# A change to a kernel

A Trainium2 kernel in raw Bass. Each change is traced through the code before it is run; then its result is given, and at the end why.

## The inputs

The reference program's inputs, by name, type and shape:

~~~text
L0_attn_x: float32 [4, 512, 256]
L0_attn_Wqkv: float32 [256, 768]
L0_attn_bqkv: float32 [768]
L0_attn_Wout: float32 [256, 256]
L0_attn_bout: float32 [256]
L0_ffn_gate_w: float32 [8, 256]
L0_ffn_gate_b: float32 [8]
L0_ffn_w1: float32 [8, 512, 256]
L0_ffn_b1: float32 [8, 512]
L0_ffn_w2: float32 [8, 256, 256]
L0_ffn_b2: float32 [8, 256]
L1_attn_Wq: float32 [256, 256]
L1_attn_bq: float32 [256]
L1_attn_Wk: float32 [128, 256]
L1_attn_bk: float32 [128]
L1_attn_Wv: float32 [128, 256]
L1_attn_bv: float32 [128]
L1_attn_Wo: float32 [256, 256]
L1_attn_bo: float32 [256]
L1_attn_rand_matrix: float32 [8, 16]
L1_ffn_W1: float32 [1024, 256]
L1_ffn_W2: float32 [256, 1024]
L1_ffn_W3: float32 [1024, 256]
~~~

## The kernel

This version passes the check below. Parts that the changes do not touch are left out, as marked.

~~~python
from contextlib import ExitStack
import numpy as np
import concourse.bass as bass
from concourse import mybir
ALU = mybir.AluOpType
ACT = mybir.ActivationFunctionType
F32 = mybir.dt.float32
F32R = mybir.dt.float32r
F16 = mybir.dt.float16
U32 = mybir.dt.uint32
I32 = mybir.dt.int32
AX_X = mybir.AxisListType.X
P = 128
BATCH, SEQ, D = 4, 512, 256
TOKENS = BATCH * SEQ
TILES = TOKENS // P
BATCH_P = P // BATCH
BT = SEQ // P
KC = D // P
EPS = 1e-5
E, I = 8, 256
# ... lines 22 to 24 left out
H, HD = 16, 16
HALF = HD // 2
HKV = 8
MASK = -10000.0
SK = 64
NB = 2 * -(-((2 * TOKENS + E * (P - 1)) // P) // 2)
# ... lines 31 to 40 left out
def f32(ap):
    return ap.bitcast(F32)
# ... lines 43 to 61 left out
class Norm:
    def __init__(self, nc, sem, g, tag, slots, rows=None):
        self.nc, self.g, self.slots, self.rows = nc, g, slots, rows
# ... lines 65 to 70 left out
        self.turned = s("turned")
# ... lines 72 to 99 left out
    def stats_of_tile(self, b, i, x_block):
        self.nc.vector.bn_stats(self.g.bn6[:, self.slot(b), i, :], x_block(i)).then_inc(self.stats_done, 1)
# ... lines 102 to 107 left out
    def normalise_tiles(self, b, tiles, x_block):
        nc, g, q = self.nc, self.g, self.slot(b)
        for i in tiles:
            last = nc.vector.tensor_scalar(self.xn()[:, q, i, :], x_block(i), g.bn2[:, q, i, 0:1],
                                           g.rstd[:, q, i:i + 1], ALU.subtract, ALU.mult)
        return last
    def rstd(self, pool, b):
        nc, g, q = self.nc, self.g, self.slot(b)
        pool.wait_ge(self.var_done, b + 1)
        nc.gpsimd.tensor_tensor(g.var_eps[:, q, :], g.bn2[:, q, :, 1], g.eps[:, 0:BT], ALU.add) \
            .then_inc(self.eps_done, 1)
        pool.wait_ge(self.eps_done, b + 1)
        nc.gpsimd.tensor_tensor(g.rstd[:, q, :], g.var_eps[:, q, :], g.neg_half[:, 0:BT], ALU.pow) \
            .then_inc(self.rstd_done, 1)
    def rstd_and_shift(self, pool, b, minus_mean, shift, shift_done):
        nc, g, q = self.nc, self.g, self.slot(b)
        pool.wait_ge(self.var_done, b + 1)
        nc.gpsimd.tensor_tensor(g.var_eps[:, q, :], g.bn2[:, q, :, 1], g.eps[:, 0:BT], ALU.add) \
            .then_inc(self.eps_done, 1)
        nc.gpsimd.tensor_scalar(minus_mean[:, q, :], g.bn2[:, q, :, 0], -1.0, None, ALU.mult)
        pool.wait_ge(self.eps_done, b + 1)
        nc.gpsimd.tensor_tensor(g.rstd[:, q, :], g.var_eps[:, q, :], g.neg_half[:, 0:BT], ALU.pow) \
            .then_inc(self.rstd_done, 1)
# ... lines 131 to 139 stand in the diff
        last.then_inc(self.xn_done, 1)
    def normalise(self, dve, b, x_block):
        nc, g, q = self.nc, self.g, self.slot(b)
        dve.wait_ge(self.rstd_done, b + 1)
        if not isinstance(b, int) or b >= self.slots:
            dve.wait_ge(self.turned, b - self.slots + 1)
        for i in range(BT):
            last = nc.vector.tensor_scalar(self.xn()[:, q, i, :], x_block(i), g.bn2[:, q, i, 0:1],
                                           g.rstd[:, q, i:i + 1], ALU.subtract, ALU.mult)
        last.then_inc(self.xn_done, 1)
    def turn(self, pe, b, banks, taken=None):
        nc, g, q = self.nc, self.g, self.slot(b)
        pe.wait_ge(self.xn_done, b + 1)
        if not isinstance(b, int) or b >= self.slots:
            pe.wait_ge(taken or self.lo_done, b - self.slots + 1)
        for k in range(KC):
            for i in range(BT):
                last = nc.tensor.transpose(g.ps[:, banks + k, i * P:(i + 1) * P],
                                           self.xn()[:, q, i, k * P:(k + 1) * P], g.ident[:, :])
        last.then_inc(self.turned, 1)
    def high(self, act, b, banks, xt_hi):
        act.wait_ge(self.turned, b + 1)
        self.nc.scalar.activation(xt_hi, self.g.ps[:, banks:banks + KC, :], ACT.Copy) \
            .then_inc(self.hi_done, 1)
    def low(self, dve, b, banks, xt_hi, xt_lo):
        dve.wait_ge(self.hi_done, b + 1)
        self.nc.vector.tensor_tensor(xt_lo, self.g.ps[:, banks:banks + KC, :], f32(xt_hi),
                                     ALU.subtract).then_inc(self.lo_done, 1)
class Choice:
    def __init__(self, nc, sem, g, norm, xt_of, banks):
        self.nc, self.g, self.norm, self.xt_of, self.banks = nc, g, norm, xt_of, banks
# ... lines 171 to 202 left out
def program(nc, ins, out):
    with ExitStack() as ctx:
        sb = lambda n, shape, dt=F32: ctx.enter_context(nc.sbuf_tensor(n, shape, dt))
        sem = lambda n: ctx.enter_context(nc.semaphore(n))
        g = Shared()
        g.ps = ctx.enter_context(nc.psum_tensor("ps", [P, 8, 512], F32))
        g.x = sb("x", [P, TILES, D])
        g.turned_dram = [nc.dram_tensor(f"x_turned{n}", (TOKENS, D), F32, kind="Internal").ap() for n in range(2)]
        g.ident = sb("ident", [P, P])
        g.neg_half = sb("neg_half", [P, 64])
# ... lines 213 to 216 left out
        g.rstd = sb("rstd", [P, BATCH, BT])
        g.ones = sb("ones", [P, P], F32R)
        g.strict = sb("strict", [P, P], F32R)
        g.column = sb("column", [P, P])
        g.ahead = sb("ahead", [P, P])
# ... lines 222 to 225 left out
        g.row = sb("row", [P, 1])
# ... lines 227 to 231 left out
        g.logits = sb("logits", [P, TILES, E])
# ... lines 233 to 255 left out
        ahead = lambda n, q, shape: nc.alloc_sbuf_tensor_at(f"{n}{q % 2}", shape, F32R, offset=nc.sbuf_top - (q + 1) * one)
# ... lines 257 to 267 left out
        ctx.enter_context(nc.sbuf_tensor("w_space", [P, one], F32, side="right"))
# ... lines 269 to 277 left out
        f.head_ones = sb("head_ones", [P, P // HD])
        f.rand_blocks = sb("rand_blocks", [P, 2, P // HD * HALF])
        f.norm = Norm(nc, sem, g, "fea_norm", 2)
# ... lines 281 to 300 left out
class Region:
    def __init__(self, nc, ctx, name, size):
# ... lines 303 to 305 left out
        ctx.enter_context(nc.sbuf_tensor(name, [P, size // 4], F32))
# ... lines 307 to 312 left out
        self.at = self.base
def constants(nc, pool, g, done):
# ... lines 315 to 324 left out
    nc.gpsimd.iota(g.ahead[:, :], [[1, P]], base=0, channel_multiplier=-1, **exact).then_inc(done, 1)
    pool.wait_ge(done, 1)
    nc.gpsimd.tensor_scalar(g.strict[:, :], g.ahead[:, :], 0.0, None, ALU.is_gt)
    nc.gpsimd.tensor_scalar(g.minus_low[:, :], g.row[:, :], float(LO_ROW), -1.0, ALU.is_ge, ALU.mult).then_inc(done, 1)
    pool.wait_ge(done, 2)
    nc.gpsimd.tensor_scalar(g.row_e[:, :], g.minus_low[:, :], float(LO_ROW), None, ALU.mult).then_inc(done, 1)
    pool.wait_ge(done, 3)
    nc.gpsimd.tensor_tensor(g.row_e[:, :], g.row_e[:, :], g.row[:, :], ALU.add).then_inc(done, 1)
# ... lines 333 to 339 left out
        last = nc.vector.scalar_tensor_tensor(out=g.x[:, t, :], in0=f.back[:, b % 3, r, i, :],
                                              scalar=g.route[:, r, t:t + 1], in1=g.x[:, t, :],
                                              op0=ALU.mult, op1=ALU.add)
    last.then_inc(f.combined, 1)
def experts_stage(nc, g, ins, which, x_dram, f):
    with ExitStack() as ctx:
        tag = f"moe{which}"
        sb = lambda n, shape, dt=F32: ctx.enter_context(nc.sbuf_tensor(f"{tag}_{n}", shape, dt))
        sem = Semaphores(nc, ctx, tag)
# ... lines 349 to 351 left out
        if which == 0:
            minus_mean = sb("minus_mean", [P, 2, BT])
            shift = sb("shift", [P, 2, BT])
# ... lines 355 to 400 left out
        ahead = narrow("ahead", [P, E, TILES])
# ... lines 402 to 424 left out
        if which == 0:
            shift_done = sem("shift_done")
# ... lines 427 to 443 left out
            norm = Norm(nc, sem, g, "norm", BATCH)
            choice = Choice(nc, sem, g, norm, lambda b: xt[b // 2][:, b % 2, :, :], BATCH)
        split = lambda t, name: [(t[0][:, k, :], t[1][:, k, :], ins[name][:, k, :]) for k in range(KC)]
        flat = lambda ap: ap.rearrange("p a n -> p (a n)")
# ... lines 448 to 466 left out
        x_block = x_of(g)
        @block.sync
        def _(sp):
            if which == 0:
                for b in range(BATCH):
                    sp.dma_start(g.x[:, b * BT:(b + 1) * BT, :], x_dram[:, b * BT:(b + 1) * BT, :]) \
                        .then_inc(x_here[b], 16)
                    if b == 0:
                        sp.dma_start(g.ident[:, :], ins["ident"]).then_inc(consts, 16)
# ... lines 476 to 544 left out
        def _(pool):
# ... lines 546 to 562 left out
            at = lambda q, n: bass.IndirectOffsetOnAxis(ap=index[:, q, n:n + 1], axis=0)
            def gather(j):
                if j >= AHEAD:
                    pool.wait_ge(x_turned, j - AHEAD + 1)
                for i in range(size(j)):
                    nc.gpsimd.indirect_dma_start(out=xs[:, j % AHEAD, i, :], out_offset=None, in_=g.xn_dram[:, :],
                                                 in_offset=at(0, 2 * j + i)).then_inc(gathered[j % AHEAD], 16)
# ... lines 570 to 585 left out
        def _(pe):
# ... lines 587 to 624 left out
            if which == 1:
                pe.wait_ge(route_done, 2)
                nc.tensor.transpose(g.ps[0:2 * TILES, 7, 0:P], route[:, :, :].rearrange("p r t -> p (r t)"),
                                    g.ident[:, :]).then_inc(route_turned, 1)
# ... lines 629 to 722 left out
        def _(act):
            def high(e):
                act.wait_ge(rec_here[e], 16)
                raw = w[1 if e < E - LOADED else 0]
                nc.scalar.activation(w[0][:, e, :], f32(raw[:, e, :]), ACT.Copy).then_inc(hi_split, 1)
            def high_biases():
                act.wait_ge(b2_here, 32)
                nc.scalar.activation(b2_hi[:, :], b2_src[:, :], ACT.Copy).then_inc(b_hi, 1)
                act.wait_ge(b1_turned, 1)
                nc.scalar.activation(b1_hi[:, :], Y_BANK, ACT.Copy).then_inc(b_hi, 1)
            def tables():
                if which == 0:
                    act.wait_ge(xn_stored, 16 * BATCH)
                    act.wait_ge(norm.turned, BATCH)
                nc.scalar.activation(blocks_of[:, :, :], g.blocks[:, :].unsqueeze(2).to_broadcast([P, NB, 2 * TILES]),
                                     ACT.Copy)
                nc.scalar.activation(rows_of[:, :, :], g.column[:, :].unsqueeze(2).to_broadcast([P, P, TILES]),
                                     ACT.Copy).then_inc(tables_done, 1)
# ... lines 741 to 744 left out
            def normalise(b):
                norm.normalise_by_scalar(act, b, x_of(g)(b), shift, shift_done)
# ... lines 747 to 773 left out
            def high_x(j):
# ... lines 775 to 777 left out
                nc.scalar.activation(xb[0][:, j % 2, 0:size(j), :, :], x_bank(j), ACT.Copy).then_inc(xhi_done, 1)
# ... lines 779 to 783 left out
            def high_y(j):
# ... lines 785 to 787 left out
                nc.scalar.activation(yb[0][:, j % 2, 0:size(j), :, :], y_bank(j), ACT.Copy).then_inc(yhi_done, 1)
            def out(j):
# ... lines 790 to 792 left out
                nc.scalar.activation(made[:, j % 2, 0:size(j), :], o_bank(j), ACT.Copy).then_inc(out_done, 1)
            def high_later(j):
                act.wait_ge(later_here, 16 * (j + 1))
                hi = jobs[j][0]
                nc.scalar.activation(hi, later[:, 0:hi.shape[1]], ACT.Copy).then_inc(later_hi, 1)
# ... lines 798 to 809 left out
            if which == 1:
# ... lines 811 to 813 left out
                nc.scalar.activation(g.w3[0][:, :, :], w3_raw[:, :, :], ACT.Copy).then_inc(w3_hi, 1)
# ... lines 815 to 819 left out
        def _(dve):
# ... lines 821 to 844 left out
            def bias_rows():
                dve.wait_ge(b_hi, 2)
                nc.vector.scalar_tensor_tensor(out=b1_row[:, :], in0=f32(b1_hi[:, :]), scalar=g.minus_low[:, :],
                                               in1=Y_BANK, op0=ALU.mult, op1=ALU.add).then_inc(b_row, 1)
                nc.vector.scalar_tensor_tensor(out=b2_row[:, :], in0=f32(b2_hi[:, :]), scalar=g.minus_low[:, :],
                                               in1=b2_src[:, :], op0=ALU.mult, op1=ALU.add).then_inc(b_row, 1)
            if which == 0:
                normalise_and_choose()
            nc.vector.tensor_tensor(margin[:, :], g.top[:, :, 1], g.top[:, :, 0], ALU.subtract).then_inc(margin_done, 1)
# ... lines 854 to 871 left out
            nc.vector.tensor_tensor_scan(flat_of(total), f32(g.ones[:, 0:TILES * E]), in_tile, 0.0,
                                         ALU.mult, ALU.add).then_inc(routed, 1)
# ... lines 874 to 877 left out
            nc.vector.tensor_tensor(flat_of(ahead), flat_of(total), in_tile, ALU.subtract).then_inc(routed, 1)
            dve.wait_ge(routed, 5)
            nc.vector.tensor_scalar(padded, padded, ROUND_P, None, ALU.subtract).then_inc(routed, 1)
# ... lines 881 to 923 left out
            slots = g.ps[:, 1, 0:NB]
# ... lines 925 to 1011 left out
def attention_stage(nc, g, ins):
    with ExitStack() as ctx:
        sb = lambda n, shape, dt=F32: ctx.enter_context(nc.sbuf_tensor(f"att_{n}", shape, dt))
        sem = Semaphores(nc, ctx, "att")
# ... lines 1016 to 1021 left out
        turns = Region(nc, ctx, "att_turns", 8192)
# ... lines 1023 to 1057 left out
        pv_done, sum_out, sum_turned, inv_done, context_done = (
# ... lines 1059 to 1063 left out
        norm = Norm(nc, sem, g, "norm", BATCH)
        after = Norm(nc, sem, g, "after", 2)
        choice = Choice(nc, sem, g, after, lambda b: (qk, part_b)[b % 2][:, :, :], 1)
        STEPS = 3
# ... lines 1068 to 1071 left out
        SHIFTED = ((0,), (1,), (2, 3))
# ... lines 1073 to 1075 left out
        LAST = BATCH - 1
# ... lines 1077 to 1090 left out
        def _(sp):
            row = lambda ap: ap.rearrange("(a n) -> a n", a=1)
# ... lines 1093 to 1106 left out
            def place_shift(w):
                sp.wait_ge(q_out, w + CARRY + 1)
                for a in range(2):
                    at = 64 * a + 3 * HD
# ... lines 1111 to 1213 left out
        def _(pe):
# ... lines 1215 to 1245 left out
            def turn_stack(w, stack, bank, done):
                b, hp = w // PAIR, w % PAIR
                for i in range(BT):
                    flat = f32(stack[min(b, LAST) % 2][:, i, :, :]).rearrange("p h c -> p (h c)")
# ... lines 1250 to 1264 left out
            def scores(t):
# ... lines 1266 to 1269 left out
                for a in range(2):
                    if t:
                        pe.wait_ge(max_done, 2 * t + a - 1)
                    at, col = slice(64 * a, 64 * a + 3 * HD), 0
# ... lines 1274 to 1279 left out
            def shifted(t):
# ... lines 1281 to 1283 left out
                for a in range(2):
                    if t:
                        pe.wait_ge(exp_done, 2 * t + a - 1)
                    at, col = slice(64 * a, 64 * a + 3 * HD + 1), 0
# ... lines 1288 to 1509 left out
        def _(act):
            def high_x(b, k, bank):
# ... lines 1512 to 1514 left out
                nc.scalar.activation(xt[0][:, k, :], g.ps[:, bank, :], ACT.Copy).then_inc(xhi_done, 1)
            def out_qk(b, i, bank):
# ... lines 1517 to 1521 left out
                nc.scalar.activation(qk[:, n % 2, :], g.ps[:, bank, :], ACT.Copy).then_inc(qk_out, 1)
            def out_v(b, i, bank):
# ... lines 1524 to 1526 left out
                nc.scalar.activation(v[:, b % 2, i, :, 0:HD], g.ps[:, bank, 0:D].rearrange("p (h d) -> p h d", d=HD),
                                     ACT.Copy).then_inc(v_out, 1)
            def high(b, i):
# ... lines 1530 to 1538 left out
                nc.scalar.activation(cols(k_stack)[:, :, 0:2, :], twice(1), ACT.Copy).then_inc(hi_done, 1)
            def out_q(w):
                act.wait_ge(q_ps, w + 1)
                if w >= 4:
                    act.wait_ge(st_ps, 2 * STEPS * (w - 3))
                nc.scalar.activation(qt[:, w % 4, :], g.ps[:, 4, :], ACT.Copy).then_inc(q_out, 1)
# ... lines 1545 to 1552 left out
            def exponentials(t):
                w, step = t // STEPS, t % STEPS
                n = sum(SEQ - j * P for j in SHIFTED[step])
                at = part(SHIFTED[step][0])
# ... lines 1557 to 1562 left out
            def out_sums(group):
# ... lines 1564 to 1566 left out
                nc.scalar.activation(summed[:, group % 4, :], g.ps[:, 7, :], ACT.Copy).then_inc(sum_out, 1)
            def high_context(b, k, bank):
# ... lines 1569 to 1571 left out
                nc.scalar.activation(ct[0][:, k, :], g.ps[:, bank, :], ACT.Copy).then_inc(chi_done, 1)
# ... lines 1573 to 1579 left out
            nc.scalar.activation(b_hi[:, :], b_src[:, :], ACT.Copy).then_inc(b_hi_done, 1)
# ... lines 1581 to 1648 left out
        def _(dve):
            tiles = lambda b: (lambda i: g.x[:, b * BT + i, :])
            def normalise(b):
                dve.wait_ge(norm.rstd_done, b + 1)
                if b:
                    dve.wait_ge(xt_ps, 2 * b)
                for i in range(BT):
                    last = nc.vector.tensor_scalar(xn[:, i, :], g.x[:, b * BT + i, :], g.bn2[:, b, i, 0:1],
                                                   g.rstd[:, b, i:i + 1], ALU.subtract, ALU.mult)
                last.then_inc(xn_done, 1)
# ... lines 1659 to 1662 left out
            def rope_a(n):
# ... lines 1664 to 1666 left out
                heads = lambda t: t[:, n % 2, :].rearrange("p (h d) -> p h d", d=HD)
# ... lines 1668 to 1675 left out
            def out_k(w):
                dve.wait_ge(k_ps, w + 1)
                if w >= 4:
                    dve.wait_ge(st_ps, 2 * STEPS * (w - 3))
# ... lines 1680 to 1693 left out
            def normalise_sums(b, i, bank):
# ... lines 1695 to 1699 left out
                nc.vector.reciprocal(inv_sum[:, i, :], sums[:, :, HD]).then_inc(inv_done, 1)
                dve.wait_ge(inv_done, n + 1)
# ... lines 1702 to 1704 left out
            def normalise_group(q, bank):
# ... lines 1706 to 1711 left out
                nc.vector.reciprocal(mine, sums[:, :, :, HD]).then_inc(inv_done, 1)
                dve.wait_ge(inv_done, n + 1)
                heads = context[:, :, q * 4 * HD:(q + 1) * 4 * HD].rearrange("p i (c d) -> p i c d", d=HD)
                nc.vector.tensor_tensor(heads, sums[:, :, :, 0:HD], mine.unsqueeze(3).to_broadcast([P, BT, 4, HD]),
                                        ALU.mult).then_inc(context_done, 1)
# ... lines 1717 to 1720 left out
            def add(b, half, bank):
                dve.wait_ge(x_biased, b + 1)
                dve.wait_ge(out_ps, 2 * b + half + 1)
                rows = g.x[:, b * BT + 2 * half:b * BT + 2 * half + 2, :].rearrange("p t d -> p (t d)")
                nc.vector.tensor_tensor(rows, rows, g.ps[:, bank, :], ALU.add).then_inc(x_added, 1)
            def may_overwrite(m):
# ... lines 1727 to 1730 left out
                else:
                    dve.wait_ge(xn_stored[m - 2], 16)
                    dve.wait_ge(after.turned, m - 1)
# ... lines 1734 to 1749 left out
            def add_back(b, half):
# ... lines 1751 to 1754 left out
                for r in range(2):
                    if r:
                        dve.wait_ge(combined, 4 * b + 2 * half + 1)
# ... lines 1758 to 1784 left out
            nc.vector.scalar_tensor_tensor(out=b_row[:, :], in0=f32(b_hi[:, :]), scalar=g.minus_low[:, :],
                                           in1=b_src[:, :], op0=ALU.mult, op1=ALU.add).then_inc(b_row_done, 1)
# ... lines 1787 to 1790 left out
            nc.vector.tensor_tensor(ct[1][:, :, 0:P], b_v[:, :].unsqueeze(2).to_broadcast([P, KC, P]),
                                    f32(ct[0][:, :, 0:P]), ALU.subtract).then_inc(bv_lo_done, 1)
# ... lines 1793 to 1876 left out
            for half in range(2):
                add(LAST, half, 2 + half)
                dve.wait_ge(x_added, 2 * LAST + half + 1)
# ... lines 1880 to 1887 left out
def hadamard_stage(nc, g, ins, which, out, stored, f):
    with ExitStack() as ctx:
        tag = f"had{which}"
        sb = lambda n, shape, dt=F32: ctx.enter_context(nc.sbuf_tensor(f"{tag}_{n}", shape, dt))
        sem = Semaphores(nc, ctx, tag)
# ... lines 1893 to 1908 left out
        norm = f.first_norm if which == 0 else f.next_norm
# ... lines 1910 to 1912 left out
        x_block = x_of(g)
        bank = lambda n, half: 2 * (n % 2) + half
# ... lines 1915 to 1918 left out
        def _(sp):
            if which == 0:
# ... lines 1921 to 1929 left out
                for n in range(BLOCKS):
                    to = slice(n * HALF, (n + 1) * HALF)
                    sp.dma_start(f.rand_blocks[n * HD:(n + 1) * HD, 0, to], ins["rand"]).then_inc(blocks_here, 16)
# ... lines 1933 to 1947 left out
        def _(pool):
# ... lines 1949 to 1951 left out
            if which == 0:
                nc.gpsimd.memset(f.rand_blocks[:, :, :], 0.0).then_inc(zeroed, 1)
# ... lines 1954 to 1973 left out
        def _(pe):
# ... lines 1975 to 1991 left out
            def second(n):
# ... lines 1993 to 1996 left out
                for i in range(BT):
                    o = g.ps[:, pair(b) + i // 2, (i % 2) * D:(i % 2 + 1) * D]
                    at = slice(i * P, (i + 1) * P)
# ... lines 2000 to 2029 left out
        def _(act):
# ... lines 2031 to 2035 left out
            def high(n):
# ... lines 2037 to 2039 left out
                nc.scalar.activation(yhi[:, n % 4, :], y[:, n % 2, :], ACT.Copy).then_inc(yhi_done, 1)
            sigmoid(0)
            for n in range(UNITS):
# ... lines 2043 to 2046 left out
                if which == 0 and n == UNITS - HC:
                    act.wait_ge(raw_here, 32)
                    for raw, w in zip(raws, (g.lqkv, g.lout)):
                        nc.scalar.activation(w[0][:, :, :], raw[:, :, :], ACT.Copy).then_inc(raw_hi, 1)
# ... lines 2051 to 2066 left out
        def _(dve):
# ... lines 2068 to 2099 left out
            for n in range(UNITS):
# ... lines 2101 to 2110 left out
                if c == 1 and b + 1 < BATCH:
                    if which == 0:
                        dve.wait_ge(f.combined, 2 * b + 4)
                    norm.stats(dve, b + 1, x_block(b + 1))
                if c == 2 and b + 1 < BATCH:
                    norm.normalise(dve, b + 1, x_block(b + 1))
                if c == 4 and b + 1 < BATCH:
                    norm.low(dve, b + 1, pair(b + 1), xt[0][:, (b + 1) % 2, :, :], xt[1][:, (b + 1) % 2, :, :])
                if which == 0 and b + 1 == BATCH:
                    if c == 1:
                        dve.wait_ge(x_added, 1)
                        f.norm.stats(dve, 0, x_block(0))
                    elif c == 2:
                        dve.wait_ge(norm.turned, BATCH - 1)
                        f.norm.normalise(dve, 0, x_block(0))
                    elif c == 4:
                        f.norm.low(dve, 0, pair(BATCH), xt[0][:, 0, :, :], xt[1][:, 0, :, :])
            add(BATCH - 1)
def features_stage(nc, g, ins, f):
    QK = 3
# ... lines 2131 to 2137 stand in the diff
    TWO_PI = 2.0 * np.pi
    ROUND = 1.5 * 2.0 ** 23
    with ExitStack() as ctx:
        sb = lambda n, shape, dt=F32: ctx.enter_context(nc.sbuf_tensor(f"fea_{n}", shape, dt))
        sem = Semaphores(nc, ctx, "fea")
        g.xn, xt = f.xn, f.xt
        bias, bout = f.bias, f.bout
        rope, rope_wide, table, head_ones, rand_blocks = f.rope, f.rope_wide, f.table, f.head_ones, f.rand_blocks
        parts = Region(nc, ctx, "fea_parts", 24576)
        part_c = parts("part_c", [P, 2, QK, SEQ])
        part_s = parts("part_s", [P, 2, QK, SEQ])
# ... lines 2149 to 2158 stand in the diff
        v = sb("v", [P, 8, HKV, HD])
# ... lines 2160 to 2185 stand in the diff
        def _(sp):
            sp.dma_start(by_sixteens(g.turned_dram[1]), g.x[:, :, :]).then_inc(x_stored, 16)
            sp.wait_ge(norm.xn_done, GROUPS)
            sp.wait_ge(x_stored, 16)
            for b in range(BATCH):
                sp.dma_start(g.x[b * BATCH_P:(b + 1) * BATCH_P, :, :], by_heads(g.turned_dram[1], b)) \
# ... lines 2192 to 2203 stand in the diff
                    pool.wait_ge(summed, t - 2)
                nc.gpsimd.tensor_tensor(
                    apart[:, t % 3, :, :, :],
                    rest[:, t % 2, 0:H, :].unsqueeze(1).to_broadcast([P, HKV, H, HALF]),
                    rest[:, t % 2, H:QKH, :].unsqueeze(2).to_broadcast([P, HKV, H, HALF]),
# ... lines 2209 to 2220 stand in the diff
                nc.gpsimd.tensor_tensor(x_block(it), x_block(it), bout[:, :].unsqueeze(1).to_broadcast([P, BT, D]),
                                        ALU.add).then_inc(x_biased, 1)
            next_norm.rstd(pool, 0)
        @block.tensor
        def _(pe):
            def turn_tables(gr):
                pe.wait_ge(widened, gr + 1)
                if gr:
                    pe.wait_ge(roped, QK * gr)
                for q in range(2):
                    for i in range(BT):
                        last = nc.tensor.transpose(g.ps[:, q, i * P:(i + 1) * P],
                                                   rope_wide[:, q, i, :, :].rearrange("p h d -> p (h d)"), g.ident[:, :])
# ... lines 2234 to 2244 left out
                                            xt[a][:, gr % 2, k, :], start=(q == 0), stop=(q == len(steps) - 1))
                last.then_inc(proj_ps, 1)
            def tile(t):
                gr, i = t // BT, t % BT
                at = slice(i * P, (i + 1) * P)
                bank = 2 + t % 3
                if t >= 3:
                    pe.wait_ge(turns_done, t - 2)
                pe.wait_ge(roped, QK * (gr + 1))
# ... lines 2254 to 2265 stand in the diff
                for q, (k, a, b) in enumerate(steps):
                    last = nc.tensor.matmul(g.ps[:, RING[2], :], g.lqkv[b][:, k, QK * P:2 * D],
                                            xt[a][:, gr % 2, k, :], start=(q == 0), stop=(q == len(steps) - 1))
                last.then_inc(v_ps, 1)
            def turn_values(gr):
                pe.wait_ge(v_biased, gr + 1)
                for i in range(BT):
                    last = nc.tensor.transpose(g.ps[:, RING[2], i * P:(i + 1) * P], v_turned[:, i * P:(i + 1) * P],
                                               g.ident[:, :])
                last.then_inc(v_back, 1)
# ... lines 2276 to 2291 stand in the diff
                if piece == 2:
                    turn_values(mine)
                if is_tile(s + 4):
                    tile(s + 4)
# ... lines 2296 to 2299 left out
                elif a == 3:
                    for c in range(QK):
                        project(gr, c)
                if a and is_tile(s - 1):
                    gather(s - 1)
            pe.wait_ge(ctx_out, TILES)
            def turn_context(it):
                for k in range(KC):
                    for i in range(BT):
                        row = context[:, it * BT + i, k * (P // HD):(k + 1) * (P // HD), :]
# ... lines 2310 to 2332 left out
        def _(act):
            def high(gr):
                if gr >= 2:
                    act.wait_ge(tile_ps, BT * (gr - 1))
                norm.high(act, gr, 0, xt[0][:, gr % 2, :, :])
            def widen(gr):
# ... lines 2339 to 2342 left out
                for q in range(2):
                    last = nc.scalar.activation(
                        rope_wide[:, q, :, :, :],
                        rope[q][:, gr * BT:(gr + 1) * BT, :].unsqueeze(2).to_broadcast([P, BT, P // HD, HD]), ACT.Copy)
                last.then_inc(widened, 1)
            def tables(gr):
                act.wait_ge(tables_ps, gr + 1)
                if gr >= 2:
                    act.wait_ge(roped, QK * (gr - 1))
                nc.scalar.activation(table[:, gr % 2, :, :], g.ps[:, 0:2, :], ACT.Copy).then_inc(tables_done, 1)
# ... lines 2353 to 2359 stand in the diff
                act.wait_ge(v_ps, gr + 1)
                nc.scalar.activation(v_turned, g.ps[:, RING[2], :], ACT.Identity, bias=bias[:, QK:QK + 1]) \
                    .then_inc(v_biased, 1)
            def values(gr):
# ... lines 2364 to 2367 left out
                nc.scalar.activation(mine.rearrange("p t k d -> p (t k d)"), g.ps[:, RING[2], :], ACT.Copy) \
                    .then_inc(v_out, 1)
            def half_sines(t):
                act.wait_ge(apart_done, t + 1)
                flat = apart[:, t % 3, :, :, :].rearrange("p k h e -> p (k h e)")
                nc.scalar.activation(flat, flat, ACT.Sin, scale=0.5 * TWO_PI).then_inc(sin_done, 1)
            def half_squares(t):
# ... lines 2375 to 2393 stand in the diff
                elif a == 3:
                    square(gr, 0)
                    square(gr, 1)
                    square(gr, 2)
# ... lines 2398 to 2405 stand in the diff
                act.wait_ge(ctx_turned, it + 1)
                if it >= 2:
                    act.wait_ge(out_ps, it - 1)
                nc.scalar.activation(ct[0][:, it % 2, :, :], g.ps[:, 2 * (it % 2):2 * (it % 2) + KC, :], ACT.Copy) \
# ... lines 2410 to 2412 left out
        def _(dve):
            def rotate(gr, c):
                dve.wait_ge(squared, QK * gr + c + 1)
                if gr >= 2:
                    dve.wait_ge(tile_ps, BT * (gr - 1))
                for q, part in enumerate((part_c, part_s)):
                    last = nc.vector.scalar_tensor_tensor(
# ... lines 2420 to 2451 stand in the diff
                    dve.wait_ge(prod_done, t - 1)
                nc.vector.tensor_reduce(sums[:, t % 2, :, :], apart[:, t % 3, :, :, :], AX_X, ALU.add) \
                    .then_inc(summed, 1)
# ... lines 2455 to 2461 stand in the diff
                if t >= 2:
                    dve.wait_ge(ctx_ps, t - 1)
                nc.vector.tensor_tensor(
# ... lines 2465 to 2474 stand in the diff
                    total(s)
                if is_tile(s + 2):
                    wholes(s + 2)
                if is_tile(s):
# ... lines 2479 to 2490 stand in the diff
                    for c in range(QK):
                        rotate(gr, c)
            def add(it):
                dve.wait_ge(x_biased, it + 1)
                dve.wait_ge(out_ps, it + 1)
                bank = 4 + 2 * (it % 2)
                nc.vector.tensor_tensor(x_block(it), x_block(it),
                                        g.ps[:, bank:bank + 2, :].rearrange("p b (t d) -> p (b t) d", d=D), ALU.add) \
                    .then_inc(x_added, 1)
            for it in range(BATCH):
                dve.wait_ge(ctx_hi, it + 1)
                nc.vector.tensor_tensor(ct[1][:, it % 2, :, :], g.ps[:, 2 * (it % 2):2 * (it % 2) + KC, :],
                                        f32(ct[0][:, it % 2, :, :]), ALU.subtract).then_inc(ctx_lo, 1)
                if it:
                    add(it - 1)
                if it == 2:
                    dve.wait_ge(x_added, 1)
                    next_norm.stats(dve, 0, x_tile(0))
            dve.wait_ge(norm.turned, GROUPS)
# ... lines 2510 to 2512 left out
def _laid_out(a):
# ... lines 2514 to 2521 left out
    inv = (1.0 / np.float32(10000.0) ** (np.arange(0, HD, 2, dtype=np.float32) / HD)).astype(np.float32)
# ... lines 2523 to 2559 left out
~~~

## The check

Each version is built for the chip and then run in the instruction-level simulator with its race detector on. The run must end, and the outputs must be finite and agree with the reference within bounds. A version can fail by a data race, a semaphore race, a deadlock, NaN or inf, wrong values, a read of memory that it has not written, or a refusal by the build. The simulator fills memory that was never written with NaN and refuses most reads of bytes that still belong to an earlier tile.

## Change 1, to the kernel above

~~~diff
--- before.py
+++ after.py
@@ -131,9 +131,11 @@
         pool.wait_ge(self.rstd_done, b + 1)
         nc.gpsimd.tensor_tensor(shift[:, q, :], minus_mean[:, q, :], g.rstd[:, q, :], ALU.mult) \
             .then_inc(shift_done, 1)
-    def normalise_by_scalar(self, act, b, x_block, shift, shift_done):
+    def normalise_by_scalar(self, act, b, x_block, shift, shift_done, before=0):
         nc, g, q = self.nc, self.g, self.slot(b)
-        act.wait_ge(shift_done, b + 1)
+        act.wait_ge(shift_done, b + 1 - before)
+        if b >= self.slots:
+            act.wait_ge(self.turned, b - self.slots + 1)
         for i in range(BT):
             last = nc.scalar.activation(self.xn()[:, q, i, :], x_block(i), ACT.Identity,
                                         bias=shift[:, q, i:i + 1], scale=g.rstd[:, q, i:i + 1])
@@ -2131,7 +2133,7 @@
     QKH = H + HKV
     ANG = P // HD * HALF
     N2 = QK * ANG
-    V0 = 256
+    N_BANK = 4
     GROUPS = BATCH
     LEAD = 8
     RING = (0, 1, 7)
@@ -2149,10 +2151,16 @@
         parts.again()
         ct = [parts(f"ct{q}", [P, 2, KC, SEQ], F32R) for q in range(2)]
         squares = sb("squares", [P, QK, SEQ])
-        norm2 = sb("norm2", [P, 4, QKH])
-        inv_norm = sb("inv_norm", [P, 4, QKH])
+        norm2 = sb("norm2", [P, BT * QKH])
+        minus_half = g.ahead[:, 0:BT * QKH]
+        inv_norm = sb("inv_norm", [P, 2, BT * QKH])
+        inv_square = norm2
+        inv_term = g.logits[:, :, :].rearrange("p t e -> p (t e)")[:, 0:BT * QKH]
+        minus_mean = sb("minus_mean", [P, 2, BT])
+        mean_shift = sb("mean_shift", [P, 2, BT])
+        round_to = sb("round_to", [P, QKH])
         turns = sb("turns", [P, 2, QKH, HALF])
-        whole = sb("whole", [P, 2, QKH, HALF])
+        whole = sb("whole", [P, QKH, HALF])
         rest = sb("rest", [P, 2, QKH, HALF])
         apart = sb("apart", [P, 3, HKV, H, HALF])
         sums = sb("sums", [P, 2, HKV, H])
@@ -2160,26 +2168,31 @@
         v_turned = rope_wide[:, 0, :, :, :].rearrange("p t h d -> p (t h d)")
         wv_prod = sb("wv_prod", [P, 2, HKV, H, HD])
         context = sb("context", [P, H, TILES, HD])
+        over_keys = sb("over_keys", [P, 2, KC, P])
         widened, tables_ps, tables_done = f.widened, f.tables_ps, f.tables_done
         proj_ps, roped, squared = sem("proj_ps"), sem("roped"), sem("squared")
-        tile_ps, clamped, inv_done = sem("tile_ps"), sem("clamped"), sem("inv_done")
+        tile_ps, norms_ps, clamped, guessed = sem("tile_ps"), sem("norms_ps"), sem("clamped"), sem("guessed")
+        newton, inv_done, mean_shifted, round_ready = sem("newton"), sem("inv_done"), sem("mean_shifted"), sem("round_ready")
         v_ps, v_biased, v_back, v_out = sem("v_ps"), sem("v_biased"), sem("v_back"), sem("v_out")
         turns_done, whole_done, rest_done = sem("turns_done"), sem("whole_done"), sem("rest_done")
         apart_done, sin_done, sin2_done = sem("apart_done"), sem("sin_done"), sem("sin2_done")
         summed, shifted, prod_done, ctx_ps, ctx_out = sem("summed"), sem("shifted"), sem("prod_done"), sem("ctx_ps"), sem("ctx_out")
+        keys_out, keys_back = sem("keys_out"), sem("keys_back")
         x_stored, x_turned, x_biased, x_added = sem("x_stored"), sem("x_turned"), sem("x_biased"), sem("x_added")
         ctx_turned, ctx_hi, ctx_lo, out_ps = sem("ctx_turned"), sem("ctx_hi"), sem("ctx_lo"), sem("out_ps")
         norm, next_norm = f.norm, f.next_norm
         x_tile = lambda it: (lambda i: g.x[:, it * BT + i, :])
         x_block = lambda it: g.x[:, it * BT:(it + 1) * BT, :]
         is_tile = lambda t: 0 <= t < TILES
-        STEPS = range(-LEAD, TILES + 3)
+        STEPS = range(-LEAD, TILES + 4)
         def front(s):
             n = s + LEAD
             return (n // BT, n % BT) if n // BT < GROUPS else (None, None)
         def values_of(s):
             n = s + LEAD - BT
             return (n // BT, n % BT) if 0 <= n // BT < GROUPS else (None, None)
+        def inverse_of(s, a):
+            return s % BT == a and 0 <= (s - a) // BT + 1 < GROUPS
         sem.clear_finished()
         block = ctx.enter_context(nc.Block(no_gpsimd_drain=True))
         @block.sync
@@ -2192,12 +2205,21 @@
                     .then_inc(x_turned, 16)
         @block.gpsimd
         def _(pool):
-            def inverse(t):
-                pool.wait_ge(clamped, t + 1)
-                if t >= 4:
-                    pool.wait_ge(turns_done, t - 3)
-                nc.gpsimd.tensor_tensor(inv_norm[:, t % 4, :], norm2[:, t % 4, :], g.neg_half[:, 0:QKH], ALU.pow) \
-                    .then_inc(inv_done, 1)
+            def refine(gr, rounds):
+                inv = inv_norm[:, gr % 2, :]
+                for n in rounds:
+                    if n == 0:
+                        pool.wait_ge(guessed, gr + 1)
+                    else:
+                        pool.wait_ge(inv_done, 3 * gr + n)
+                    nc.gpsimd.tensor_tensor(inv_square[:, :], inv, inv, ALU.mult).then_inc(newton, 1)
+                    pool.wait_ge(newton, 9 * gr + 3 * n + 1)
+                    nc.gpsimd.tensor_tensor(inv_term, inv_square[:, :], minus_half, ALU.mult) \
+                        .then_inc(newton, 1)
+                    pool.wait_ge(newton, 9 * gr + 3 * n + 2)
+                    nc.gpsimd.tensor_scalar(inv_term, inv_term, 1.5, None, ALU.add).then_inc(newton, 1)
+                    pool.wait_ge(newton, 9 * gr + 3 * n + 3)
+                    nc.gpsimd.tensor_tensor(inv, inv_term, inv, ALU.mult).then_inc(inv_done, 1)
             def differences(t):
                 pool.wait_ge(rest_done, t + 1)
                 if t >= 3:
@@ -2209,12 +2231,14 @@
                     ALU.subtract).then_inc(apart_done, 1)
             for s in STEPS:
                 gr, a = front(s)
-                if is_tile(s + 3):
-                    inverse(s + 3)
                 if is_tile(s + 2):
                     differences(s + 2)
+                if inverse_of(s, 0):
+                    refine(s // BT + 1, (0, 1))
+                elif inverse_of(s, 1):
+                    refine((s - 1) // BT + 1, (2,))
                 if a == 0 and gr:
-                    norm.rstd(pool, gr)
+                    norm.rstd_and_shift(pool, gr, minus_mean, mean_shift, mean_shifted)
             pool.wait_ge(x_turned, 16 * BATCH)
             pool.wait_ge(prod_done, TILES)
             for it in range(BATCH):
@@ -2254,12 +2278,18 @@
                 for c in range(QK):
                     out = g.ps[:, bank, c * ANG:(c + 1) * ANG]
                     nc.tensor.matmul(out, part_c[:, gr % 2, c, at], rand_blocks[:, 0, :], start=True, stop=False)
-                    nc.tensor.matmul(out, part_s[:, gr % 2, c, at], rand_blocks[:, 1, :], start=False, stop=True)
-                for c in range(QK):
-                    heads = slice(N2 + c * (P // HD), N2 + (c + 1) * (P // HD))
-                    last = nc.tensor.matmul(g.ps[:, bank, heads], squares[:, c, at], head_ones[:, :],
-                                            start=True, stop=True)
+                    last = nc.tensor.matmul(out, part_s[:, gr % 2, c, at], rand_blocks[:, 1, :], start=False, stop=True)
                 last.then_inc(tile_ps, 1)
+            def norms(gr):
+                pe.wait_ge(squared, QK * (gr + 1))
+                if gr:
+                    pe.wait_ge(clamped, 2 * gr)
+                for i in range(BT):
+                    for c in range(QK):
+                        heads = slice(N2 + i * QKH + c * (P // HD), N2 + i * QKH + (c + 1) * (P // HD))
+                        last = nc.tensor.matmul(g.ps[:, N_BANK, heads], squares[:, c, i * P:(i + 1) * P],
+                                                head_ones[:, :], start=True, stop=True)
+                last.then_inc(norms_ps, 1)
             def project_values(gr):
                 pe.wait_ge(roped, QK * (gr + 1))
                 steps = [(k, a, b) for k in range(KC) for a, b in ((0, 0), (0, 1), (1, 0))]
@@ -2276,16 +2306,30 @@
             def gather(t):
                 pe.wait_ge(prod_done, t + 1)
                 if t >= 2:
+                    pe.wait_ge(keys_out, t - 1)
+                for half in range(KC):
+                    for k in range(HKV):
+                        row = wv_prod[:, t % 2, k, half * (H // 2):(half + 1) * (H // 2), :]
+                        last = nc.tensor.matmul(g.ps[:, 5 + t % 2, half * P:(half + 1) * P],
+                                                row.rearrange("p h d -> p (h d)"), g.ident[:, :], is_transpose=True,
+                                                start=(k == 0), stop=(k == HKV - 1))
+                last.then_inc(ctx_ps, 1)
+            def turn_back(t):
+                pe.wait_ge(keys_out, t + 1)
+                if t >= 2:
                     pe.wait_ge(ctx_out, t - 1)
-                for k in range(HKV):
-                    last = nc.tensor.matmul(g.ps[:, 5 + t % 2, 0:D], g.ident[:, :],
-                                            wv_prod[:, t % 2, k, :, :].rearrange("p h d -> p (h d)"),
-                                            start=(k == 0), stop=(k == HKV - 1))
-                last.then_inc(ctx_ps, 1)
+                for half in range(KC):
+                    last = nc.tensor.transpose(g.ps[:, 5 + t % 2, D + half * P:D + (half + 1) * P],
+                                               over_keys[:, t % 2, half, :], g.ident[:, :])
+                last.then_inc(keys_back, 1)
             for s in STEPS:
                 gr, a = front(s)
+                if is_tile(s - 2):
+                    turn_back(s - 2)
                 if (a == 0 or gr is None) and is_tile(s - 1):
                     gather(s - 1)
+                if inverse_of(s, 0):
+                    norms(s // BT + 1)
                 mine, piece = values_of(s)
                 if a == 2 and gr:
                     turn(gr)
@@ -2353,7 +2397,7 @@
             def square(gr, c):
                 act.wait_ge(proj_ps, QK * gr + c + 1)
                 if gr:
-                    act.wait_ge(tile_ps, BT * gr)
+                    act.wait_ge(norms_ps, gr)
                 nc.scalar.activation(squares[:, c, :], g.ps[:, RING[c], :], ACT.Square,
                                      bias=bias[:, c:c + 1]).then_inc(squared, 1)
             def bias_values(gr):
@@ -2375,19 +2419,28 @@
                 act.wait_ge(sin_done, t + 1)
                 flat = apart[:, t % 3, :, :, :].rearrange("p k h e -> p (k h e)")
                 nc.scalar.activation(flat, flat, ACT.Square).then_inc(sin2_done, 1)
+            def summed_keys(t):
+                act.wait_ge(ctx_ps, t + 1)
+                if t >= 2:
+                    act.wait_ge(keys_back, t - 1)
+                nc.scalar.activation(over_keys[:, t % 2, :, :].rearrange("p k n -> p (k n)"), g.ps[:, 5 + t % 2, 0:D],
+                                     ACT.Copy).then_inc(keys_out, 1)
             def out_of_psum(t):
-                act.wait_ge(ctx_ps, t + 1)
+                act.wait_ge(keys_back, t + 1)
                 nc.scalar.activation(context[:, :, t, :],
-                                     g.ps[:, 5 + t % 2, 0:D].rearrange("p (h d) -> p h d", d=HD), ACT.Copy,
+                                     g.ps[:, 5 + t % 2, D:2 * D].rearrange("p (h d) -> p h d", d=HD), ACT.Copy,
                                      scale=-2.0 * (H // HKV) / HD).then_inc(ctx_out, 1)
             for s in STEPS:
                 gr, a = front(s)
                 if is_tile(s + 1):
                     half_sines(s + 1)
                     half_squares(s + 1)
+                if is_tile(s - 2):
+                    out_of_psum(s - 2)
                 if a == 0 and gr:
                     widen(gr)
                 elif a == 1 and gr:
+                    norm.normalise_by_scalar(act, gr, x_tile(gr), mean_shift, mean_shifted, 1)
                     tables(gr)
                 elif a == 2 and gr:
                     high(gr)
@@ -2398,8 +2451,8 @@
                 mine, piece = values_of(s)
                 if piece == 1:
                     bias_values(mine)
-                if is_tile(s - 2):
-                    out_of_psum(s - 2)
+                if is_tile(s - 1):
+                    summed_keys(s - 1)
                 if piece == 2:
                     values(mine)
             for it in range(BATCH):
@@ -2420,32 +2473,42 @@
                         out=part[:, gr % 2, c, :], in0=g.ps[:, RING[c], :], scalar=bias[:, c:c + 1],
                         in1=table[:, gr % 2, q, :], op0=ALU.add, op1=ALU.mult)
                 last.then_inc(roped, 1)
-            def clamp(t):
+            def guess(gr):
+                dve.wait_ge(norms_ps, gr + 1)
+                if gr:
+                    dve.wait_ge(inv_done, 3 * gr)
+                if gr >= 2:
+                    dve.wait_ge(turns_done, BT * (gr - 1))
+                sums_of_squares = g.ps[:, N_BANK, N2:N2 + BT * QKH]
+                nc.vector.tensor_scalar(norm2[:, :], sums_of_squares, 1e-12, None, ALU.max).then_inc(clamped, 1)
+                nc.vector.tensor_scalar(minus_half, sums_of_squares, 1e-12, -0.5, ALU.max, ALU.mult) \
+                    .then_inc(clamped, 1)
+                dve.wait_ge(clamped, 2 * gr + 2)
+                nc.vector.tensor_scalar(inv_norm[:, gr % 2, :].bitcast(I32), norm2[:, :].bitcast(I32),
+                                        -0.5, float(0x5f3759df), ALU.mult, ALU.add).then_inc(guessed, 1)
+            def angles(t):
                 dve.wait_ge(tile_ps, t + 1)
-                if t >= 4:
-                    dve.wait_ge(inv_done, t - 3)
-                nc.vector.tensor_scalar(norm2[:, t % 4, :], g.ps[:, 2 + t % 3, N2:N2 + QKH], 1e-12, None, ALU.max) \
-                    .then_inc(clamped, 1)
-            def angles(t):
-                dve.wait_ge(inv_done, t + 1)
+                dve.wait_ge(inv_done, 3 * (t // BT + 1))
                 if t >= 2:
                     dve.wait_ge(rest_done, t - 1)
                 nc.vector.scalar_tensor_tensor(
                     out=turns[:, t % 2, :, :], in0=g.ps[:, 2 + t % 3, 0:N2].rearrange("p (n e) -> p n e", e=HALF),
-                    scalar=1.0 / TWO_PI, in1=inv_norm[:, t % 4, :].unsqueeze(2).to_broadcast([P, QKH, HALF]),
+                    scalar=1.0 / TWO_PI, in1=inv_norm[:, t // BT % 2, t % BT * QKH:(t % BT + 1) * QKH].unsqueeze(2).to_broadcast([P, QKH, HALF]),
                     op0=ALU.mult, op1=ALU.mult).then_inc(turns_done, 1)
             def wholes(t):
                 dve.wait_ge(turns_done, t + 1)
-                if t >= 2:
-                    dve.wait_ge(rest_done, t - 1)
-                nc.vector.tensor_scalar(whole[:, t % 2, :, :], turns[:, t % 2, :, :], ROUND, ROUND,
-                                        ALU.add, ALU.subtract).then_inc(whole_done, 1)
+                if t:
+                    dve.wait_ge(rest_done, t)
+                nc.vector.tensor_tensor(whole[:, :, :], turns[:, t % 2, :, :],
+                                        round_to[:, :].unsqueeze(2).to_broadcast([P, QKH, HALF]), ALU.add) \
+                    .then_inc(whole_done, 1)
             def rests(t):
                 dve.wait_ge(whole_done, t + 1)
                 if t >= 2:
                     dve.wait_ge(apart_done, t - 1)
-                nc.vector.tensor_tensor(rest[:, t % 2, :, :], turns[:, t % 2, :, :], whole[:, t % 2, :, :],
-                                        ALU.subtract).then_inc(rest_done, 1)
+                nc.vector.scalar_tensor_tensor(out=rest[:, t % 2, :, :], in0=whole[:, :, :], scalar=ROUND,
+                                               in1=turns[:, t % 2, :, :], op0=ALU.subtract, op1=ALU.subtract) \
+                    .then_inc(rest_done, 1)
             def total(t):
                 dve.wait_ge(sin2_done, t + 1)
                 if t >= 2:
@@ -2455,7 +2518,8 @@
             def shift(t):
                 dve.wait_ge(summed, t + 1)
                 flat = sums[:, t % 2, :, :].rearrange("p k h -> p (k h)")
-                nc.vector.tensor_scalar(flat, flat, HALF / 2.0, None, ALU.subtract).then_inc(shifted, 1)
+                nc.vector.scalar_tensor_tensor(out=flat, in0=f32(g.ones[:, 0:1]).to_broadcast([P, HKV * H]),
+                                               scalar=-HALF / 2.0, in1=flat, op0=ALU.mult, op1=ALU.add).then_inc(shifted, 1)
             def weigh(t):
                 dve.wait_ge(shifted, t + 1)
                 dve.wait_ge(v_out, t // BT + 1)
@@ -2465,10 +2529,10 @@
                     wv_prod[:, t % 2, :, :, :],
                     sums[:, t % 2, :, :].unsqueeze(3).to_broadcast([P, HKV, H, HD]),
                     v[:, t % 8, :, :].unsqueeze(2).to_broadcast([P, HKV, H, HD]), ALU.mult).then_inc(prod_done, 1)
+            nc.vector.memset(round_to[:, :], ROUND).then_inc(round_ready, 1)
+            dve.wait_ge(round_ready, 1)
             for s in STEPS:
                 gr, a = front(s)
-                if is_tile(s + 3):
-                    clamp(s + 3)
                 if is_tile(s + 2):
                     angles(s + 2)
                 if is_tile(s):
@@ -2479,12 +2543,12 @@
                     shift(s)
                 if is_tile(s + 2):
                     rests(s + 2)
+                if inverse_of(s, 0):
+                    guess(s // BT + 1)
                 if is_tile(s):
                     weigh(s)
                 if a == 0 and gr:
                     norm.stats(dve, gr, x_tile(gr))
-                elif a == 1 and gr:
-                    norm.normalise(dve, gr, x_tile(gr))
                 elif a == 2 and gr:
                     norm.low(dve, gr, 0, xt[0][:, gr % 2, :, :], xt[1][:, gr % 2, :, :])
                 elif a == 3:
~~~

### Trace

**Step 1. Hunks in order.**
- `normalise_by_scalar`: gains `before` and a wait on `turned` for `b >= slots`.
- `V0` goes; `N_BANK = 4`.
- Buffers: `norm2` [P,96], `inv_norm` [P,2,96], aliases `minus_half` (`g.ahead`), `inv_square` (`norm2`), `inv_term` (`g.logits`); new `minus_mean`, `mean_shift`, `round_to`; one-slot `whole`.
- `over_keys`, new semaphores, `STEPS` one longer, `inverse_of`.
- Pool: `inverse` becomes `refine`; `rstd` becomes `rstd_and_shift`.
- PE: head-norm matmuls move from `tile` to `norms` in bank 4.
- PE: `gather` becomes accumulating transposes; `turn_back` writes columns D:2D of banks 5/6.
- ACT: `square` waits `norms_ps`; new `summed_keys`; `out_of_psum` moves; normalisation moves to ACT.
- DVE: `clamp` becomes `guess`; `angles`, `wholes`, `rests`, `shift` are rewritten; `round_to` is set.

**Step 2. Constants.** ANG = 8·8 = 64, N2 = 192, QKH = 24, BT·QKH = 96. `norms` writes bank 4, columns 192..287. `tile(t)` uses `bank = 2 + t % 3`, so tiles 2, 5, 8, 11, 14 use bank 4, columns 0..191. `inverse_of(s, 0)` holds at s = -4, 0, 4, 8 and `inverse_of(s, 1)` at s = -3, 1, 5, 9. `g.ahead` and `g.logits` have 128 columns and their aliases need 96.

**Step 3. Bank 4, group 0.** `norms(0)` runs at PE s = -4 and `guess(0)` reads after `norms_ps` ≥ 1. Can `tile(2)` (PE s = -2) write bank 4 during that read? `turn(1)` precedes it in the step and waits `xn_done` ≥ 2. That count comes from ACT `normalise_by_scalar(1)`, behind `mean_shifted` ≥ 1, which Pool issues after `refine(0)` has waited `guessed` ≥ 1. This chain orders the pair.

**Step 4. Bank 4, group 1.** `norms(1)` runs at PE s = 0 with `pe.wait_ge(squared, QK * (gr + 1))` = 6 and `pe.wait_ge(clamped, 2 * gr)` = 2. DVE at s = 0 runs `angles(2)`, which reads `g.ps[:, 2 + t % 3, 0:N2]`, bank 4, after `tile_ps` ≥ 3 and `inv_done` ≥ 3.
- Does `norms(1)` follow `angles(2)`? `clamped` = 2 came from `guess(0)` at s = -4. `squared` = 6 comes from ACT s = -1. The latest `turns_done` wait on PE is in `tile(3)`, ≥ 1, which covers `angles(0)` only. The value 3 is first awaited by `tile(5)` at s = 1. `turn_back(-2)` and `gather(-1)` do not run.
- Does `angles(2)` follow `norms(1)`? `tile_ps` = 3 was reached at s = -2, and `norms_ps` ≥ 2 is first awaited on DVE in `guess(1)`, later in the step.

Both are released close after `squared` = 6, since DVE's `rotate(1, 2)` waits on the same count just before `angles(2)`. The Trainium skill, "PSUM — Partial Sum Buffer", states that two engines on one bank and quadrant collide even on disjoint columns, and that guarding goes by bank, not address. Both accesses span 128 partitions. A PE write and a DVE read of bank 4 are unordered here.

**Step 5. Bank 4, group 2.** At PE s = 4, `norms(2)` is followed by `tile(8)` into bank 4, waiting `turns_done` ≥ 6 (`angles(5)`, DVE s = 3) and `roped` ≥ 9 (DVE s = 3). `guess(2)` reads bank 4 at DVE s = 4 once `norms_ps` = 3. Here a = 0, so no `turn` intervenes, and no printed wait joins the two. This is a second unordered pair. The written-bits are unharmed, because each `start=True`/`start=False` pair in `tile` is adjacent on PE.

**Step 6. Banks 5/6.** `summed_keys(t)` waits `ctx_ps` ≥ t+1, `turn_back(t)` waits `keys_out` ≥ t+1, `out_of_psum(t)` waits `keys_back` ≥ t+1. Can `gather(t+2)` write while `out_of_psum(t)` reads the same bank? For t = 0, `gather(2)` at s = 3 follows `turn_back(1)`, which waits `keys_out` ≥ 2, from `summed_keys(1)` at ACT s = 2, issued after `out_of_psum(0)` on ScalarE's FIFO queue. That is queue order plus a later completion rather than a direct wait. `over_keys` reuse is closed by `keys_back` ≥ t-1. The last tile gets `turn_back(15)` and `out_of_psum(15)` at s = 17, inside the range.

**Step 7. Accumulating transposes.** Each half takes eight fp32 transposes, `start` on k = 0; the halves run one after the other, so half 1 clearing the bits does not disturb finished half 0. The same PSUM page says that 1- and 2-byte transposes never accumulate and that an fp32 transpose sets its bits. Whether the builder accepts `is_transpose=True` with `start=False`, the Trainium skill does not say; this stays an open risk.

**Step 8. Newton chain.** `newton` gains 3 per round: group 0 awaits 1..9, group 1 awaits 10..18. `inv_done` gains 3 per group, and `angles` waits `3 * (t // BT + 1)`, 12 for t = 15. `guess(gr)` rewrites `norm2` and `minus_half` after `inv_done` ≥ 3·gr, and its `inv_norm` slot after `turns_done` ≥ 4(gr-1). Pool overwrites `norm2` only after `guessed`. `inv_term` is written before it is read. The integer guess passes through fp32 and loses low bits only; three rounds refine it. Any later users of `g.ahead` and `g.logits` would be in lines left out.

**Step 9. Deadlock.** Pool s = 0: `differences(2)` needs `rests(2)`, which precedes `guess(1)` on DVE. `refine(1, (2,))` at s = 1 follows `differences(3)`, and `angles(4)` at s = 2 needs `inv_done` = 6, reachable by then. `square(1, ·)` needs `norms_ps` ≥ 1 from s = -4. `summed_keys(s-1)` needs `gather(s-1)`, whose predecessors on PE need only earlier ACT and DVE work in the printed lines. No cycle appears.

**Step 10. Normalisation.** `mean_shifted` counts groups 1..3 as 1..3, matching `b + 1 - before`. With 2 slots, group 2 waits `turned` ≥ 1 and group 3 waits ≥ 2. The reload of `g.x` still waits `norm.xn_done` ≥ 4, now raised by ACT. In `experts_stage` slots = 4, so the new wait never fires.

**Step 11. Arithmetic.** `rests` now gives (whole − ROUND) − turns, the negative of the old value; the sine is squared afterwards, so the sign drops out. `shift` gives −4 + flat as before. One-slot `whole` is guarded by `rest_done` ≥ t, and `round_to` by `round_ready`. SBUF growth is a few KiB and the total cannot be formed.

**Step 12. Weighing.** The missing order on bank 4 between `norms(1)` and `angles(2)` at s = 0 follows from printed waits and exists on every schedule; `tile(8)` against `guess(2)` repeats it at s = 4. A refusal of the accumulating transpose would come earlier but is only possible. The version is expected to fail by a PSUM bank conflict; a pass would need the check to compare addresses only.

Verdict before the run: it fails with a data race (chance of passing: 20 in 100).

### Result

The version failed with a data race.

~~~text
PsumBankConflict: PSUM bank conflict (core 0): DVE READ(ps) and the earlier PE WRITE(ps) both use PSUM bank 4, partitions 0-31, and nothing orders them: the earlier instruction is PE instruction #4323 and engine DVE is only synchronized with PE instructions through #4319.
Prior Instruction I-14846 :  PE Matmult out=[dt.float32@ps_set+2264:[[4096, 128], [1, 8]]] in=[dt.float32@head_ones_set:[[8, 128], [1, 8]], dt.float32@fea_squares_set+128:[[1536, 128], [1, 128]]] start_tensor_calc=True stop_tensor_calc=True tile_size=(128, 128) tile_position=(0, 0) 
Current Instruction I-15907 : DVE TensorScalarPtr wait:S[fea_rest_done]>=1 out=[dt.float32@fea_turns_set:[[384, 128], [1, 192]]] in=[dt.float32@ps_set+2048:[[4096, 128], [1, 192]], 0.15915494309189535, dt.float32@fea_inv_norm_set+48:[[192, 128], [1, 24], [0, 8]]] op0=AluOpType.mult reverse0=False op1=AluOpType.mult reverse1=False apply_transpose=False is_tensor_scalar_addr=False is_scalar_tensor_tensor=True is_tensor_tensor_scan=False negate_second_output=False  update:S[fea_turns_done]++1
~~~

## Trying a fix

Step 4 found this: I-15907 is `angles(2)` (ps+2048, inv_norm+48), I-14846 is `norms(1)` at ps+2264, PE #4323 past #4319. `norms` needs a `turns_done` wait. Bank-4 tiles also need `clamped`: step 5's `tile(8)`/`guess(2)`, and `tile(5)`/`guess(1)`.

~~~diff
--- before.py
+++ after.py
@@ -2273,4 +2273,6 @@
                 at = slice(i * P, (i + 1) * P)
                 bank = 2 + t % 3
+                if bank == N_BANK:
+                    pe.wait_ge(clamped, 2 * (gr + 1))
                 if t >= 3:
                     pe.wait_ge(turns_done, t - 2)
@@ -2285,4 +2287,5 @@
                 if gr:
                     pe.wait_ge(clamped, 2 * gr)
+                    pe.wait_ge(turns_done, BT * gr - 1)
                 for i in range(BT):
                     for c in range(QK):
~~~

`norms(1..3)` wait `turns_done` 3, 7, 11, raised before `guess(gr)` in the same DVE step; `angles(11)` then follows `norms_ps` 4. Tiles 2, 5, 8, 11, 14 wait `clamped` 2, 4, 6, 6, 8, whose `norms` precede them on PE. No cycle appears. What remains is a fault hidden so far: the accumulating transposes' values, or left-out users of `g.ahead` and `g.logits`. Chance of passing: 72 in 100.

The patched version passed the check.

The run confirms that with both hunks no conflict remains in the simulator; neither was tested alone, and the patched version was not run on a chip. The patch cures the fault and keeps the change. For `norms(2)`, the 7 awaited in the second hunk is more order than needed: the last read of bank 4 before it is `angles(5)`, count 6, and `gather(3)`, earlier in the same PE step, already waits `prod_done` ≥ 4, from `weigh(3)`, which DVE issues after `angles(5)`. Given up by the first hunk is overlap of `tile(5)` and `tile(8)` with their group's `guess`.

## Why change 1 failed

The rule that decides the case is in the message and in the Trainium skill, "PSUM — Partial Sum Buffer": two engines on one bank and quadrant collide even on disjoint columns. A chip would raise a collision error and could read wrong data whenever the two overlap (not run). In the original kernel these matmuls sat inside `tile(t)`, behind `turns_done` ≥ t − 2.

The trace in hindsight. Steps 4 and 5 hold in the printed waits. The first run stopped before it reached the pair of step 5, and the patched version orders that pair too. The trace missed a third pair: `tile(5)` at PE s = 1 waits `turns_done` ≥ 3, raised before `guess(1)` reads bank 4, and no printed wait puts it after that read. The doubt of step 7 is settled for the builder and the simulator: the patched version keeps the accumulating transposes and its values agree with the reference, which says nothing about the chip. The closure of step 6 by ScalarE queue order was accepted by the race detector. Steps 3, 8 and 9 rested partly on left-out lines: the local `turn`, any later users of `g.ahead` and `g.logits`, and part of the PE loop; the passing run raised nothing against them.

To carry over. When matmuls move to a fixed PSUM bank that a rotating index such as `2 + t % 3` also visits, list step by step which other engine reads that bank, and which writes follow each read. Each such pair that shares a 32-partition quadrant needs a semaphore chain, even where the columns are disjoint.
